# A change to a kernel

A Trainium2 kernel in raw Bass. Each change is traced through the code before it is run; then its result is given, and at the end why.

## The inputs

From the reference program:

~~~python
kernel_name = 'mk_gnn_resnorm_d1_gnn_r32_1f46d2'
_drawn_inputs = setup_inputs
def setup_inputs(seed: int=0):
    np.random.seed(seed)
    _w = jnp.asarray
    def _rec_inputs():
        import jax
        import jax.numpy as jnp
        _gk = jax.random.key(seed)
        x = -0.0003713 + 1 * jax.random.normal(jax.random.fold_in(_gk, 1), (50000, 128), jnp.float32)
        _s = jax.random.randint(jax.random.fold_in(_gk, 2), (25000,), 0, 50000, jnp.int32)
        _d = jax.random.randint(jax.random.fold_in(_gk, 3), (25000,), 0, 50000, jnp.int32)
        _loop = jnp.arange(50000, dtype=jnp.int32)
        src = jnp.concatenate([_s, _d, _loop])
        dst = jnp.concatenate([_d, _s, _loop])
        _o = jnp.argsort(dst, stable=True)
        src = src[_o]
        dst = dst[_o]
        return (x, src, dst)
    x, src, dst = _rec_inputs()
    def _L0_gnn_setup():
        import jax, jax.numpy as jnp
        import numpy as np
        NUM_NODES = 3125
        NUM_EDGES = 50000
        IN_DIM = 128
        OUT_DIM = 128
        key = jax.random.key(seed)
        k_x, k_e, k_ws, k_bs, k_wn, k_bn = jax.random.split(key, 6)
        bound = 1.0 / np.sqrt(IN_DIM)
        return {'x': jax.random.normal(k_x, (NUM_NODES, IN_DIM), dtype=jnp.float32), 'W_self': jax.random.uniform(k_ws, (OUT_DIM, IN_DIM), jnp.float32, -bound, bound), 'b_self': jax.random.uniform(k_bs, (OUT_DIM,), jnp.float32, -bound, bound), 'W_neigh': jax.random.uniform(k_wn, (OUT_DIM, IN_DIM), jnp.float32, -bound, bound), 'b_neigh': jax.random.uniform(k_bn, (OUT_DIM,), jnp.float32, -bound, bound), 'edge_index': jax.random.randint(k_e, (2, NUM_EDGES), 0, NUM_NODES, dtype=jnp.int64)}
    _L0_gnn_all = _L0_gnn_setup()
    _L0_gnn_in = {k: v for k, v in _L0_gnn_all.items() if k in ('W_self', 'b_self', 'W_neigh', 'b_neigh')}
    del _L0_gnn_all
    return {'x': x, 'src': src, 'dst': dst, 'L0_gnn_W_self': _L0_gnn_in['W_self'], 'L0_gnn_b_self': _L0_gnn_in['b_self'], 'L0_gnn_W_neigh': _L0_gnn_in['W_neigh'], 'L0_gnn_b_neigh': _L0_gnn_in['b_neigh']}
def setup_inputs(seed=0):
    import zlib
    import numpy as np
    out = dict(_drawn_inputs(seed))
    spreads = {}
    factors = {}
    for name, (base, spread) in spreads.items():
        noise = np.random.default_rng([zlib.crc32(name.encode()), seed]).standard_normal(out[name].shape)
        drawn = base * np.exp(spread * noise) if base else spread * noise
        out[name] = jnp.asarray(drawn.astype(out[name].dtype))
    for name, factor in factors.items():
        out[name] = (out[name] * factor).astype(out[name].dtype)
    return out
~~~

## The kernel

This version passes the check below. Parts that the changes do not touch are left out, as marked.

~~~python
import numpy as np
import concourse.bass as bass
from concourse import mybir
from contextlib import ExitStack
FP32 = mybir.dt.float32
BF16 = mybir.dt.bfloat16
INT32 = mybir.dt.int32
ALU = mybir.AluOpType
ACT = mybir.ActivationFunctionType
AXIS_X = mybir.AxisListType.X
P = 128
NODES, DIM, EDGES = 50000, 128, 100000
EPS = 1e-5
EDGE_ROWS = 125
EDGE_COLS = EDGES // EDGE_ROWS
BLOCK = 200
BLOCKS = EDGES // BLOCK
BLOCKS_PER_ROW = EDGE_COLS // BLOCK
# ... lines 19 to 22 left out
COLUMNS = 4
SPREAD = 99
ENTRIES = SPREAD * COLUMNS
WINDOW = 312
SHIFT_BITS = 8
# ... lines 28 to 33 stand in the diff
DEEP = 4
# ... lines 35 to 38 left out
PICK_AT = (0, 192, 472)
PICK = 800
LONGEST = WINDOW - P
LAP = 4096
# ... lines 43 to 48 left out
RING = 84
GATHER_SEMS = 8
SUM_BANKS = 3
LOAD = 4
GEN_EDGES = 125
# ... lines 54 to 60 left out
        def sb(name, shape, dtype=FP32):
            return ctx.enter_context(nc.sbuf_tensor(name, shape, dtype))
        def sem(name):
            return ctx.enter_context(nc.semaphore(name))
# ... lines 65 to 81 left out
def build_constants(nc, sb, sem, w_self, b_self, w_neigh, b_neigh):
    k = Constants()
# ... lines 84 to 90 stand in the diff
    k.wn = sb("wn", [P, DIM])
    k.wsum = sb("wsum", [P, DIM])
# ... lines 93 to 96 left out
    k.bs_row = sb("bs_row", [1, DIM])
    k.bn_row = sb("bn_row", [1, DIM])
    k.bias_row = sb("bias_row", [1, 2, DIM])
    k.bias_rest = sb("bias_rest", [1, 2, 2, DIM])
    k.bias_part = sb("bias_part", [1, 3, 2, DIM], BF16)
    k.bias = sb("bias", [BIAS_ROWS, TRIO, DIM], BF16)
    k.row0 = sb("row0", [P, P])
    k.is_row0 = sb("is_row0", [P, 1])
# ... lines 105 to 108 left out
def return_sems(k, sem):
    k.iotas = sem("iotas")
    k.weights_landed = sem("weights_landed")
    k.bn_landed = sem("bn_landed")
    k.consts_made = sem("consts_made")
    k.weights_turned = sem("weights_turned")
    k.weights_copied = sem("weights_copied")
    k.parts_made = sem("parts_made")
    k.parts_landed = sem("parts_landed")
def build_common_case(nc, ctx, k, x, src, dst, out):
    def sb(name, shape, dtype=FP32):
        return ctx.enter_context(nc.sbuf_tensor(name, shape, dtype))
    def sem(name):
        return ctx.enter_context(nc.semaphore(name))
# ... lines 123 to 160 stand in the diff
    chunk_dst = sb("chunk_dst", [P, ENTRIES])
    first_node = sb("first_node", [P, ENTRIES])
    local = sb("local", [P, ENTRIES])
# ... lines 164 to 170 stand in the diff
    expected = sb("expected", [1, TRIOS])
# ... lines 172 to 186 left out
    minus_mean = [sb(f"minus_mean{i}", [P, TRIO]) for i in range(DEEP)]
# ... lines 188 to 211 stand in the diff
    firsts_spread = sem("firsts_spread")
# ... lines 213 to 250 left out
    cleared_at = {lap_read_by(lap): lap for lap in range(LAPS - 1)}
# ... lines 252 to 270 stand in the diff
                sp.dma_start(x_in[tau % DEEP][0:tiles_of(tau)[1], 0:tiles_of(tau)[0], :], rows_of(x, tau)).then_inc(x_landed[tau % DEEP], 16)
# ... lines 272 to 277 left out
            def store_degrees(part, j0, j1):
                sp.wait_ge(degrees_done, part)
                for j in range(j0, j1):
                    sp.dma_start(degrees_dram[j * SPREAD * PARTS:(j + 1) * SPREAD * PARTS, :].rearrange("(p a) n -> p a n", a=PARTS),
                                 degrees[:, j, :].unsqueeze(1).to_broadcast([SPREAD, PARTS, P])).then_inc(degrees_stored, 16)
                sp.wait_ge(degrees_stored, 16 * j1)
            def store(tau):
                tiles, rows = tiles_of(tau)
                sp.wait_ge(result_done, tau + 1)
# ... lines 287 to 300 stand in the diff
                sp.dma_start(k.bias[TRIO * PARTS:BIAS_ROWS, q, :], k.bias_part[:, :, 1, :]).then_inc(k.parts_landed, 16)
# ... lines 302 to 314 left out
            for i in range(DEEP):
# ... lines 316 to 361 stand in the diff
                    pool.wait_ge(gathered[tau % GATHER_SEMS], gathers_upto(tau - GATHER_SEMS))
                if c >= RING:
                    pool.wait_ge(triples_summed, (c - RING) // TRIO + 2)
                nc.gpsimd.indirect_dma_start(ring[:, c % RING, :], None, x,
                                             bass.IndirectOffsetOnAxis(ap=chunk_src[:, c:c + 1], axis=0)
# ... lines 367 to 377 left out
        def _(dve):
            chain = [0]
            def link(ins):
                chain[0] += 1
# ... lines 382 to 509 stand in the diff
                dve.wait_ge(firsts_spread, part)
                link(v.tensor_copy(first_node[:, c0:c1], list_bank[:, 0:c1 - c0]))
                v.tensor_copy(offset_all[:, t0:t1], first_node[0:1, c0:c1:TRIO])
                v.tensor_tensor(carry[:, carry0:carry1], chunk_dst[:, carry0 * TRIO + TRIO - 1:carry1 * TRIO:TRIO],
                                first_node[:, (carry0 + 1) * TRIO:carry1 * TRIO + 1:TRIO], ALU.is_equal)
                link(v.tensor_tensor(local[:, c0:c1].rearrange("p (t q) -> p t q", q=TRIO),
                                     chunk_dst[:, c0:c1].rearrange("p (t q) -> p t q", q=TRIO),
                                     first_node[:, c0:c1:TRIO].unsqueeze(2).to_broadcast([P, t1 - t0, TRIO]), ALU.subtract))
# ... lines 518 to 527 stand in the diff
                dve.wait_ge(fields_turned, part)
                v.tensor_copy(chunk_src[:, c0:c1], list_bank[:, 0:c1 - c0]).then_inc(chunks_known, 1)
                v.tensor_copy(chunk_dst[:, c0:c1], list_bank[:, c1 - c0:2 * (c1 - c0)]).then_inc(chunks_known, 1)
# ... lines 531 to 536 stand in the diff
                firsts = first_node[0:1, 0:TRIOS * TRIO + 1]
                starts = firsts[:, 0:TRIOS * TRIO:TRIO]
                link(v.tensor_tensor(gap[:], firsts[:, 1:CHUNKS + 1], firsts[:, 0:CHUNKS], ALU.subtract))
                count(0, gap[:], LONGEST, ALU.is_gt)
                link(v.tensor_tensor(gap[:, 0:TRIOS - 1], firsts[:, 1:(TRIOS - 1) * TRIO:TRIO], starts[:, 0:TRIOS - 1], ALU.subtract))
                count(1, gap[:, 0:TRIOS - 1], SPANS[1][0], ALU.is_lt)
# ... lines 543 to 556 left out
                v.reduce_sum(checks[0:SPREAD, 3:4], kept_in_tile[:], AXIS_X).then_inc(checks_done, 1)
# ... lines 558 to 563 left out
            def build_picks(tau):
                if tau >= DEEP:
                    dve.wait_ge(triples_summed, tau - DEEP + 1)
                for c in chunks_of(tau):
                    q = c % TRIO
                    lo, hi = SPANS[q]
                    ins = v.tensor_scalar(pick[tau % DEEP][:, PICK_AT[q]:PICK_AT[q] + hi - lo], columns[:, lo:hi],
                                          local[:, c:c + 1], None, ALU.is_equal)
                ins.then_inc(pick_built, 1)
            def residual(tau):
# ... lines 574 to 578 left out
                v.scalar_tensor_tensor(y[tau % DEEP][0:rows, 0:tiles, :],
                                       h_bank[b][0:rows, 0:tiles * DIM].rearrange("p (q d) -> p q d", q=tiles), 0.0,
                                       x_in[tau % DEEP][0:rows, 0:tiles, :], ALU.max, ALU.add).then_inc(y_done, 1)
# ... lines 582 to 588 left out
            def statistics(tau):
# ... lines 590 to 592 left out
                for q in range(tiles):
                    ins = v.bn_stats(stats[b][0:rows, q, :], y[b][0:rows, q, :])
                ins.then_inc(stats_done, 1)
            def aggregate(tau):
# ... lines 597 to 599 left out
                for q in range(tiles):
                    ins = v.bn_aggr(mean_var[b][0:rows, q, :], stats[b][0:rows, q, :])
                ins.then_inc(mean_var_done, 1)
# ... lines 603 to 607 left out
            def scale_mean(tau):
# ... lines 609 to 611 left out
                v.scalar_tensor_tensor(minus_mean[b][0:rows, 0:tiles], mean_var[b][0:rows, 0:tiles, 0], -1.0,
                                       rstd[b][0:rows, 0:tiles], ALU.mult, ALU.mult).then_inc(norm_ready, 1)
            def later_lists(t):
# ... lines 615 to 629 left out
                    degrees_end(1, 2)
# ... lines 631 to 639 stand in the diff
                    degrees_start(2, COLUMNS)
# ... lines 641 to 654 stand in the diff
# ... lines 655 to 658 left out
            degrees_bits(0, 1, range(6, SHIFT_BITS))
# ... lines 660 to 681 left out
# ... lines 682 to 691 stand in the diff
            def turn_x(tau):
# ... lines 693 to 697 left out
                for q in range(tiles):
                    ins = nc.tensor.transpose(xt_bank[b][:, q * P:q * P + rows], x_in[tau % DEEP][0:rows, q, :], k.identity[0:rows, 0:rows])
                ins.then_inc(xt_turned, 1)
            def sum_chunks(tau):
# ... lines 702 to 709 left out
                for c in chunks:
                    q = c % TRIO
                    lo, hi = SPANS[q]
                    ins = mm(sums[:, lo:hi], ring[:, c % RING, :], pick[tau % DEEP][:, PICK_AT[q]:PICK_AT[q] + hi - lo],
                             start=(tau == 0 and q == 0), stop=(c == chunks[-1]), skip_group_check=True)
                ins.then_inc(triples_summed, 1)
            def products(tau):
# ... lines 717 to 726 left out
                for q in range(tiles):
                    h = h_bank[b][0:rows, q * DIM:q * DIM + DIM]
                    at = (tau * TRIO + q) * P % LAP
                    mm(h, x_t[b][:, q, 0:rows], k.wsum_t[:], start=False, stop=False)
                    ins = mm(h, sums_t[:, at:at + rows], k.wn_t[:], start=False, stop=(q == tiles - 1))
                ins.then_inc(h_done, 1)
            def turn_lists(part, j0, j1):
                pe.wait_ge(fields_done, part)
                for a in range(2):
                    for j in range(j0, j1):
                        at = (a * (j1 - j0) + j - j0) * SPREAD
                        ins = nc.tensor.transpose(list_bank[:, at:at + SPREAD], pair_value[:, a, j, :], k.identity[0:SPREAD, 0:SPREAD])
                ins.then_inc(fields_turned, 1)
            def spread_firsts(part, j0, j1):
                pe.wait_ge(chunks_known, 2 * part)
                mm(list_bank[:, 0:(j1 - j0) * SPREAD], k.row0[:], chunk_dst[:, j0 * SPREAD:j1 * SPREAD],
                   start=True, stop=True).then_inc(firsts_spread, 1)
            def later_lists(t):
                if t == 11:
                    turn_lists(2, 1, 2)
                if t == 13:
                    spread_firsts(2, 1, 2)
                if t == 39:
                    turn_lists(3, 2, COLUMNS)
                if t == 41:
                    spread_firsts(3, 2, COLUMNS)
            pe.wait_ge(k.weights_copied, 3)
            pe.wait_ge(k.parts_landed, 16 * 2 * TRIO)
            turn_lists(1, 0, 1)
            spread_firsts(1, 0, 1)
            turn_x(0)
            summed = 0
            for t in range(TRIOS):
# ... lines 760 to 767 left out
            mm(list_bank[0:1, 0:4], k.ones[:, 0:1], checks[:], start=True, stop=True).then_inc(checks_summed, 1)
        @block_.scalar
        def _(act):
            for i, w_t in enumerate((k.ws_t, k.wn_t, k.wsum_t)):
                act.wait_ge(k.weights_turned, i + 1)
                nc.scalar.copy(w_t[:], bank[3 + i][:, 0:P]).then_inc(k.weights_copied, 1)
# ... lines 774 to 780 left out
            def place_sums(tau):
                if tau % LOAD == 0:
                    load_offsets(tau)
                at = act.snap(held[tau % LOAD], min_val=0, max_val=LAP - 1)
# ... lines 785 to 797 left out
                nc.scalar.copy(sums_t[:, bass.ds(at, SPAN)], sum_bank[tau % SUM_BANKS][:, 0:SPAN]).then_inc(sums_placed, 1)
# ... lines 799 to 813 left out
            def normalise(tau):
# ... lines 815 to 819 left out
                for q in range(tiles):
                    ins = nc.scalar.activation(result[b][0:rows, q, :], y[b][0:rows, q, :], ACT.Identity,
                                               bias=minus_mean[b][0:rows, q:q + 1], scale=rstd[b][0:rows, q:q + 1])
                ins.then_inc(result_done, 1)
# ... lines 824 to 835 left out
def build_general_case(nc, ctx, k, x, src, dst, out):
    ROW = DIM + 4
    def sb(name, shape, dtype=FP32):
        return ctx.enter_context(nc.sbuf_tensor(name, shape, dtype))
    def sem(name):
        return ctx.enter_context(nc.semaphore(name))
# ... lines 842 to 905 left out
    with nc.Block() as block:
        @block.sync
        def _(sp):
            def program(sp):
                sp.dma_start(bs[:], k.inputs[1].rearrange("(a d) -> a d", a=1).partition_broadcast(P)).then_inc(bs_landed, 16)
# ... lines 911 to 914 left out
                with sp.Fori(0, GEN_STEPS, 1) as s:
                    edges = bass.ds(s * GEN_EDGES, GEN_EDGES)
                    sp.dma_start(dst_line[:], dst[edges].rearrange("(a e) -> a e", a=1).partition_broadcast(GEN_EDGES)).then_inc(step_landed, 16)
                    sp.dma_start(dst_own[:], dst[edges].rearrange("(e a) -> e a", a=1)).then_inc(step_landed, 16)
                    sp.dma_start(src_own[:], src[edges].rearrange("(e a) -> e a", a=1)).then_inc(step_landed, 16)
# ... lines 920 to 955 left out
                    def link(ins):
                        links[0] += 1
                        ins.then_inc(order, 1)
                        dve.wait_ge(order, s * EDGE_LINKS + links[0])
# ... lines 960 to 978 left out
                    def link(ins):
                        links[0] += 1
                        ins.then_inc(order, 1)
                        dve.wait_ge(order, n * TILE_LINKS + (GEN_STEPS * EDGE_LINKS + links[0]))
# ... lines 983 to 995 left out
        def _(pe):
            def program(pe):
                mm = nc.tensor.matmul
# ... lines 999 to 1038 left out
~~~

## The check

Each version is built for the chip and then run in the instruction-level simulator with its race detector on. The run must end, and the outputs must be finite and agree with the reference within bounds. A version can fail by a data race, a semaphore race, a deadlock, NaN or inf, wrong values, a read of memory that it has not written, or a refusal by the build. The simulator fills memory that was never written with NaN and refuses most reads of bytes that still belong to an earlier tile. The race detector takes semaphore waits and drains, with what follows from them, as order. Queue order serves between TensorE's matmuls and transposes, except in the row-tile case below; on another engine it does not order a compute instruction's write after an earlier compute instruction's read, whatever the distance. It also counts as data races, when nothing orders them, two engines on one PSUM bank and 32-partition quadrant, reads included; two matmuls from different row tiles of one tiling mode into one bank and quadrant; and two Pool instructions in which different Q7 cores both read or both write the same 16 partitions, the cores being counted from each operand's start partition. A wait on an engine's compute instruction covers its earlier compute instructions. Most reads of SBUF or PSUM bytes last written under another tensor's name are refused, padding included.

## Change 1, to the kernel above

~~~diff
--- before.py
+++ after.py
@@ -28,6 +28,7 @@
 HIGH_BITS = -(1 << 16)
 PAD = 400
 NO_NODE = 65535
+AT_ONCE = 2
 TRIO = 3
 TRIOS = -(-TILES // TRIO)
 FIRST_TRIOS = SPREAD // TRIO
@@ -84,7 +85,6 @@
     k.column = sb("column", [P, P])
     k.partition = sb("partition", [P, 1])
     k.identity = sb("identity", [P, P])
-    k.before = sb("before", [P, P])
     k.ones = sb("ones", [P, 1])
     k.eps = sb("eps", [P, 1])
     k.ws = sb("ws", [P, DIM])
@@ -123,38 +123,39 @@
     def scratch(name, shape, dtype):
         return nc.dram_tensor(name, shape, dtype, kind="Internal").ap()
     w_self, b_self, w_neigh, b_neigh = k.inputs
-    words_padded = scratch("words_padded", (EDGES + PAD, 1), INT32)
-    kept_upto_dram = scratch("kept_upto_dram", (BLOCKS, BLOCK), FP32)
-    ends_dram = scratch("ends_dram", (1, EDGE_ROWS * 2 * BLOCKS_PER_ROW), FP32)
+    src_padded = scratch("src_padded", (EDGES + PAD, 1), INT32)
+    dst_padded = scratch("dst_padded", (EDGES + PAD, 1), INT32)
     degrees_dram = scratch("degrees_dram", (ENTRIES * PARTS, P), BF16)
     edge_src = sb("edge_src", [EDGE_ROWS, EDGE_COLS], INT32)
     edge_dst = sb("edge_dst", [EDGE_ROWS, EDGE_COLS + 1], INT32)
     flag_a = sb("flag_a", [EDGE_ROWS, EDGE_COLS])
     flag_b = sb("flag_b", [EDGE_ROWS, EDGE_COLS])
-    kept_upto = sb("kept_upto", [EDGE_ROWS, EDGE_COLS])
-    dst_if_kept = sb("dst_if_kept", [EDGE_ROWS, EDGE_COLS], INT32)
-    edge_words = sb("edge_words", [EDGE_ROWS, EDGE_COLS], INT32)
-    pad_words = sb("pad_words", [1, PAD], INT32)
-    rows_before = sb("rows_before", [EDGE_ROWS, 1])
-    ends = sb("ends", [EDGE_ROWS, 2, BLOCKS_PER_ROW])
-    all_ends = sb("all_ends", [SPREAD, EDGE_ROWS, 2, BLOCKS_PER_ROW])
-    below = [sb(f"below{j}", [SPREAD, EDGE_ROWS * BLOCKS_PER_ROW]) for j in range(COLUMNS)]
+    pads = sb("pads", [1, 2, PAD], INT32)
+    end_dst = sb("end_dst", [1, BLOCKS], INT32)
+    end_at = sb("end_at", [1, BLOCKS])
+    ends = sb("ends", [1, 2, BLOCKS])
+    ones_row = sb("ones_row", [1, P])
+    below = [sb(f"below{j}", [SPREAD, BLOCKS]) for j in range(COLUMNS)]
+    dst_ahead = sb("dst_ahead", [SPREAD, COLUMNS, BLOCK])
+    rank_bound = sb("rank_bound", [SPREAD, COLUMNS])
     limit = sb("limit", [SPREAD, COLUMNS])
     counts = sb("counts", [SPREAD, 2, COLUMNS])
     block = sb("block", [SPREAD, 2, COLUMNS])
     block_index = sb("block_index", [SPREAD, 2, COLUMNS], INT32)
     in_block = sb("in_block", [SPREAD, 2, COLUMNS])
-    kept_block = sb("kept_block", [SPREAD, COLUMNS, BLOCK])
-    dst_block = sb("dst_block", [SPREAD, COLUMNS, BLOCK], INT32)
+    dst_block = sb("dst_block", [SPREAD, 2, COLUMNS, BLOCK], INT32)
     place = sb("place", [SPREAD, 2, COLUMNS])
     place_index = sb("place_index", [SPREAD, 2, COLUMNS], INT32)
     checks = sb("checks", [P, 4])
     check_sums = sb("check_sums", [1, 4])
     check_all = sb("check_all", [1, 1])
-    window = [sb(f"window{i}", [SPREAD, COLUMNS, WINDOW], INT32) for i in range(2)]
-    low = sb("low", [SPREAD, COLUMNS, WINDOW], INT32)
-    moves = sb("moves", [SPREAD, COLUMNS, WINDOW], INT32)
-    first_low = sb("first_low", [SPREAD, COLUMNS])
+    src_window = sb("src_window", [SPREAD, COLUMNS, WINDOW], INT32)
+    dst_window = sb("dst_window", [SPREAD, COLUMNS, WINDOW + 1], INT32)
+    tile_dst = sb("tile_dst", [SPREAD, COLUMNS, WINDOW + 1], INT32)
+    words = [sb(f"words{i}", [SPREAD, AT_ONCE, WINDOW], INT32) for i in range(2)]
+    flag = sb("flag", [SPREAD, AT_ONCE, WINDOW])
+    moves = sb("moves", [SPREAD, AT_ONCE, WINDOW], INT32)
+    first_dst = sb("first_dst", [SPREAD, COLUMNS])
     pair_field = sb("pair_field", [SPREAD, 2, COLUMNS, P], INT32)
     pair_value = sb("pair_value", [SPREAD, 2, COLUMNS, P])
     chunk_src = sb("chunk_src", [P, ENTRIES], INT32)
@@ -164,7 +165,6 @@
     carry = sb("carry", [P, TRIOS])
     offset_all = sb("offset_all", [1, ENTRIES // TRIO], INT32)
     offsets = sb("offsets", [1, ENTRIES // TRIO + LOAD], INT32)
-    tile_window = [sb(f"tile_window{i}", [SPREAD, COLUMNS, WINDOW], INT32) for i in range(2)]
     raw_at = sb("raw_at", [SPREAD, WINDOW])
     kept_in_tile = sb("kept_in_tile", [SPREAD, COLUMNS])
     degrees = sb("degrees", [SPREAD, COLUMNS, P], BF16)
@@ -188,24 +188,20 @@
     result = [sb(f"result{i}", [P, TRIO, DIM]) for i in range(DEEP)]
     bank = [ctx.enter_context(nc.psum_tensor(f"bank{i}", [P, 512], FP32)) for i in range(8)]
     sum_bank, xt_bank, h_bank, list_bank = bank[0:3], bank[3:5], bank[5:7], bank[7]
+    ends_bank = bank[0:2]
     edges_landed = sem("edges_landed")
     next_landed = sem("next_landed")
     next_set = sem("next_set")
     pads_set = sem("pads_set")
     padded_stored = sem("padded_stored")
-    row_counts = sem("row_counts")
-    rows_summed = sem("rows_summed")
-    upto_done = sem("upto_done")
-    upto_stored = sem("upto_stored")
-    ends_done = sem("ends_done")
-    ends_stored = sem("ends_stored")
     ends_landed = sem("ends_landed")
+    ends_known = sem("ends_known")
+    ends_spread = sem("ends_spread")
     blocks_found = sem("blocks_found")
     block_landed = [sem(f"block_landed{i}") for i in range(2 * COLUMNS)]
     places_found = sem("places_found")
     window_landed = [sem(f"window_landed{i}") for i in range(COLUMNS)]
     tile_window_landed = [sem(f"tile_window_landed{i}") for i in range(COLUMNS)]
-    words_done = sem("words_done")
     fields_done = sem("fields_done")
     fields_turned = sem("fields_turned")
     chunks_known = sem("chunks_known")
@@ -252,19 +248,19 @@
     with nc.Block() as block_:
         @block_.sync
         def _(sp):
-            sp.dma_start(edge_src[:], src.rearrange("(p e) -> p e", p=EDGE_ROWS)).then_inc(edges_landed, 16)
-            sp.dma_start(edge_dst[:, 0:EDGE_COLS], dst.rearrange("(p e) -> p e", p=EDGE_ROWS)).then_inc(edges_landed, 16)
-            sp.wait_ge(next_set, 1)
-            sp.dma_start(edge_dst[0:EDGE_ROWS - 1, EDGE_COLS:EDGE_COLS + 1],
-                         dst.rearrange("(p e) -> p e", p=EDGE_ROWS)[1:EDGE_ROWS, 0:1],
-                         allow_slow_non_contiguous=True).then_inc(next_landed, 16)
+            sp.dma_start(end_dst[:], dst.rearrange("(b e) -> b e", e=BLOCK)[:, BLOCK - 1:BLOCK].rearrange("b o -> o b"),
+                         allow_slow_non_contiguous=True).then_inc(ends_landed, 16)
+            for padded, edges in ((dst_padded, dst), (src_padded, src)):
+                sp.dma_start(padded[0:EDGES, :].rearrange("(p e) o -> p (e o)", p=EDGE_ROWS),
+                             edges.rearrange("(p e) -> p e", p=EDGE_ROWS)).then_inc(padded_stored, 16)
+            sp.wait_ge(pads_set, 2)
+            for a, padded in enumerate((src_padded, dst_padded)):
+                sp.dma_start(padded[EDGES:EDGES + PAD, :].rearrange("e o -> o e"), pads[:, a, :]).then_inc(padded_stored, 16)
             sp.dma_start(k.ws[:], w_self).then_inc(k.weights_landed, 16)
             sp.dma_start(k.wn[:], w_neigh).then_inc(k.weights_landed, 16)
             sp.dma_start(k.bs_row[:], b_self.rearrange("(a d) -> a d", a=1)).then_inc(k.weights_landed, 16)
             sp.dma_start(k.bn_row[:], b_neigh.rearrange("(a d) -> a d", a=1)).then_inc(k.weights_landed, 16)
             sp.dma_start(k.bn[:], b_neigh.rearrange("(a d) -> a d", a=1).partition_broadcast(P)).then_inc(k.bn_landed, 16)
-            sp.wait_ge(pads_set, 1)
-            sp.dma_start(words_padded[EDGES:EDGES + PAD, :].rearrange("e o -> o e"), pad_words[:]).then_inc(padded_stored, 16)
             def load_x(tau):
                 if tau >= DEEP:
                     sp.wait_ge(y_done, tau - DEEP + 1)
@@ -287,14 +283,12 @@
                 sp.dma_start(rows_of(out, tau), result[tau % DEEP][0:rows, 0:tiles, :]).then_inc(stored[tau % DEEP], 16)
             for tau in range(DEEP):
                 load_x(tau)
-            sp.wait_ge(ends_done, 1)
-            sp.dma_start(ends_dram[0, :].rearrange("(p w) -> p w", p=EDGE_ROWS), ends[:].rearrange("p a b -> p (a b)")).then_inc(ends_stored, 16)
-            sp.wait_ge(upto_done, 1)
-            sp.dma_start(kept_upto_dram.rearrange("(p b) e -> p (b e)", p=EDGE_ROWS), kept_upto[:]).then_inc(upto_stored, 16)
-            sp.wait_ge(ends_stored, 16)
-            sp.dma_start(all_ends[:].rearrange("p a b c -> p (a b c)"), ends_dram.partition_broadcast(SPREAD)).then_inc(ends_landed, 16)
-            sp.wait_ge(words_done, 1)
-            sp.dma_start(words_padded[0:EDGES, :].rearrange("(p e) o -> p (e o)", p=EDGE_ROWS), edge_words[:]).then_inc(padded_stored, 16)
+            sp.dma_start(edge_src[:], src.rearrange("(p e) -> p e", p=EDGE_ROWS)).then_inc(edges_landed, 16)
+            sp.dma_start(edge_dst[:, 0:EDGE_COLS], dst.rearrange("(p e) -> p e", p=EDGE_ROWS)).then_inc(edges_landed, 16)
+            sp.wait_ge(next_set, 1)
+            sp.dma_start(edge_dst[0:EDGE_ROWS - 1, EDGE_COLS:EDGE_COLS + 1],
+                         dst.rearrange("(p e) -> p e", p=EDGE_ROWS)[1:EDGE_ROWS, 0:1],
+                         allow_slow_non_contiguous=True).then_inc(next_landed, 16)
             sp.wait_ge(k.parts_made, 3)
             for q in range(TRIO):
                 sp.dma_start(k.bias[q * PARTS:(q + 1) * PARTS, q, :], k.bias_part[:, :, 0, :]).then_inc(k.parts_landed, 16)
@@ -316,46 +310,46 @@
                 sp.wait_ge(stored[i], 16 * len(range(i, TRIOS, DEEP)))
         @block_.gpsimd
         def _(pool):
-            def iota(out_, pattern, multiplier):
-                return nc.gpsimd.iota(out_, pattern, base=0, channel_multiplier=multiplier, allow_small_or_imprecise_dtypes=True)
+            def iota(out_, pattern, multiplier, base=0):
+                return nc.gpsimd.iota(out_, pattern, base=base, channel_multiplier=multiplier, allow_small_or_imprecise_dtypes=True)
+            iota(end_at[:], [[BLOCK, BLOCKS]], 0, BLOCK - 1).then_inc(k.iotas, 1)
+            iota(limit[:], [[P * SPREAD, COLUMNS]], P).then_inc(k.iotas, 1)
             iota(k.column[:], [[1, P]], 0).then_inc(k.iotas, 1)
             iota(k.partition[:], [[1, 1]], 1).then_inc(k.iotas, 1)
-            iota(limit[:], [[P * SPREAD, COLUMNS]], P).then_inc(k.iotas, 1)
+            iota(raw_at[:], [[1, WINDOW]], 0).then_inc(k.iotas, 1)
             iota(columns[:], [[1, SPAN]], 0).then_inc(k.iotas, 1)
-            iota(raw_at[:], [[1, WINDOW]], 0).then_inc(k.iotas, 1)
             iota(expected[:], [[TRIO * P, TRIOS]], 0).then_inc(k.iotas, 1)
             nc.gpsimd.memset(sums_t[:, 0:MARGIN], 0.0).then_inc(sums_cleared, 1)
             nc.gpsimd.memset(sums_t[:, LAP:LAP + MARGIN], 0.0).then_inc(sums_cleared, 1)
-            pool.wait_ge(upto_stored, 16)
-            def load_kept_blocks(js):
+            def load_blocks(a, js):
                 for j in js:
-                    nc.gpsimd.indirect_dma_start(kept_block[:, j, :], None, kept_upto_dram,
-                                                 bass.IndirectOffsetOnAxis(ap=block_index[:, 0, j:j + 1], axis=0)
-                                                 ).then_inc(block_landed[j], 16)
+                    nc.gpsimd.indirect_dma_start(dst_block[:, a, j, :], None, dst.rearrange("(b e) -> b e", e=BLOCK),
+                                                 bass.IndirectOffsetOnAxis(ap=block_index[:, a, j:j + 1], axis=0)
+                                                 ).then_inc(block_landed[a * COLUMNS + j], 16)
             def load_windows(js):
                 for j in js:
-                    nc.gpsimd.indirect_dma_start(window[0][:, j, :], None, words_padded,
-                                                 bass.IndirectOffsetOnAxis(ap=place_index[:, 0, j:j + 1], axis=0)
-                                                 ).then_inc(window_landed[j], 16)
+                    for mine, padded in ((dst_window, dst_padded), (src_window, src_padded)):
+                        nc.gpsimd.indirect_dma_start(mine[:, j, :], None, padded,
+                                                     bass.IndirectOffsetOnAxis(ap=place_index[:, 0, j:j + 1], axis=0)
+                                                     ).then_inc(window_landed[j], 16)
+            def load_tile_windows(js):
+                for j in js:
+                    nc.gpsimd.indirect_dma_start(tile_dst[:, j, :], None, dst_padded,
+                                                 bass.IndirectOffsetOnAxis(ap=place_index[:, 1, j:j + 1], axis=0)
+                                                 ).then_inc(tile_window_landed[j], 16)
             pool.wait_ge(blocks_found, 1)
-            load_kept_blocks([0])
-            pool.wait_ge(blocks_found, 2)
-            load_kept_blocks(range(1, COLUMNS))
-            pool.wait_ge(padded_stored, 32)
+            load_blocks(0, [0])
+            pool.wait_ge(padded_stored, 64)
             pool.wait_ge(places_found, 1)
             load_windows([0])
+            pool.wait_ge(blocks_found, 2)
+            load_blocks(0, range(1, COLUMNS))
             pool.wait_ge(blocks_found, 3)
-            for j in range(COLUMNS):
-                nc.gpsimd.indirect_dma_start(dst_block[:, j, :], None, dst.rearrange("(b e) -> b e", e=BLOCK),
-                                             bass.IndirectOffsetOnAxis(ap=block_index[:, 1, j:j + 1], axis=0)
-                                             ).then_inc(block_landed[COLUMNS + j], 16)
+            load_blocks(1, range(COLUMNS))
             pool.wait_ge(places_found, 2)
+            load_tile_windows(range(COLUMNS))
+            pool.wait_ge(places_found, 3)
             load_windows(range(1, COLUMNS))
-            pool.wait_ge(places_found, 3)
-            for j in range(COLUMNS):
-                nc.gpsimd.indirect_dma_start(tile_window[0][:, j, :], None, words_padded,
-                                             bass.IndirectOffsetOnAxis(ap=place_index[:, 1, j:j + 1], axis=0)
-                                             ).then_inc(tile_window_landed[j], 16)
             def gather(c):
                 tau = c // TRIO
                 if c % TRIO == 0 and tau >= GATHER_SEMS:
@@ -382,128 +376,115 @@
                 ins.then_inc(dve_order, 1)
                 dve.wait_ge(dve_order, chain[0])
             v = nc.vector
+            v.memset(pads[:, 0, :], 0).then_inc(pads_set, 1)
+            v.memset(pads[:, 1, :], NODES).then_inc(pads_set, 1)
             v.memset(edge_dst[:, EDGE_COLS:EDGE_COLS + 1], NO_NODE).then_inc(next_set, 1)
-            v.memset(pad_words[:], NODES + 1).then_inc(pads_set, 1)
+            v.memset(ones_row[:], 1.0)
+            dve.wait_ge(k.iotas, 4)
+            v.tensor_scalar(k.identity[:], k.column[:], k.partition[:, 0:1], None, ALU.is_equal).then_inc(k.consts_made, 1)
+            link(v.tensor_scalar(k.is_row0[:], k.partition[:], 0.0, None, ALU.is_equal))
+            v.tensor_scalar(k.row0[:], k.column[:], 0.0, k.is_row0[:, 0:1], ALU.mult, ALU.add)
+            dve.wait_ge(ends_landed, 16)
+            v.tensor_tensor(ends[:, 0, :], end_at[:], end_dst[:], ALU.subtract).then_inc(ends_known, 1)
+            v.tensor_copy(ends[:, 1, :], end_dst[:]).then_inc(ends_known, 1)
             v.memset(k.ones[:], 1.0)
             v.memset(k.eps[:], EPS)
             v.memset(checks[:], 0.0)
             for i in range(DEEP):
                 v.memset(degrees_t[i][:], 1.0)
             link(v.memset(k.bias[:], 0.0))
-            dve.wait_ge(k.iotas, 2)
-            v.tensor_scalar(k.before[:], k.column[:], k.partition[:, 0:1], None, ALU.is_gt)
-            v.tensor_scalar(k.identity[:], k.column[:], k.partition[:, 0:1], None, ALU.is_equal).then_inc(k.consts_made, 1)
-            link(v.tensor_scalar(k.is_row0[:], k.partition[:], 0.0, None, ALU.is_equal))
-            link(v.tensor_scalar(k.row0[:], k.column[:], 0.0, k.is_row0[:, 0:1], ALU.mult, ALU.add))
-            dve.wait_ge(edges_landed, 32)
-            v.tensor_tensor(flag_a[:], edge_src[:], edge_dst[:, 0:EDGE_COLS], ALU.not_equal)
-            dve.wait_ge(next_landed, 16)
-            link(v.tensor_tensor(flag_b[:], edge_dst[:, 1:EDGE_COLS + 1], edge_dst[:, 0:EDGE_COLS], ALU.is_equal))
-            link(v.tensor_tensor(flag_b[:], flag_a[:], flag_b[:], ALU.max))
-            v.tensor_tensor_scan(kept_upto[:], flag_b[:], flag_b[:], 0.0, ALU.add, ALU.max).then_inc(row_counts, 1)
-            dve.wait_ge(rows_summed, 1)
-            link(v.tensor_copy(rows_before[:], list_bank[0:EDGE_ROWS, 0:1]))
-            link(v.tensor_copy(checks[0:EDGE_ROWS, 2:3], kept_upto[:, EDGE_COLS - 1:EDGE_COLS]))
-            v.tensor_scalar(kept_upto[:], kept_upto[:], rows_before[:, 0:1], None, ALU.add).then_inc(upto_done, 1)
-            dve.wait_ge(upto_done, 1)
-            v.tensor_copy(ends[:, 0, :], kept_upto[:, BLOCK - 1:EDGE_COLS:BLOCK])
-            v.tensor_copy(ends[:, 1, :], edge_dst[:, BLOCK - 1:EDGE_COLS:BLOCK]).then_inc(ends_done, 1)
-            link(v.scalar_tensor_tensor(dst_if_kept[:], edge_dst[:, 0:EDGE_COLS], 1.0, flag_b[:], ALU.add, ALU.mult))
-            v.scalar_tensor_tensor(edge_words[:], edge_src[:], 16, dst_if_kept[:], ALU.logical_shift_left, ALU.bitwise_or).then_inc(words_done, 1)
-            dve.wait_ge(k.weights_landed, 64)
-            v.tensor_tensor(k.wsum[:], k.ws[:], k.wn[:], ALU.add).then_inc(k.consts_made, 1)
-            v.tensor_copy(k.bias_row[:, 0, :], k.bn_row[:])
-            link(v.tensor_tensor(k.bias_row[:, 1, :], k.bs_row[:], k.bn_row[:], ALU.add))
-            v.tensor_copy(k.bias_part[:, 0, :, :], k.bias_row[:]).then_inc(k.parts_made, 1)
-            dve.wait_ge(k.parts_made, 1)
-            link(v.tensor_tensor(k.bias_rest[:, 0, :, :], k.bias_row[:], k.bias_part[:, 0, :, :], ALU.subtract))
-            v.tensor_copy(k.bias_part[:, 1, :, :], k.bias_rest[:, 0, :, :]).then_inc(k.parts_made, 1)
-            dve.wait_ge(k.parts_made, 2)
-            link(v.tensor_tensor(k.bias_rest[:, 1, :, :], k.bias_rest[:, 0, :, :], k.bias_part[:, 1, :, :], ALU.subtract))
-            v.tensor_copy(k.bias_part[:, 2, :, :], k.bias_rest[:, 1, :, :]).then_inc(k.parts_made, 1)
-            link(v.tensor_tensor(flag_a[:], edge_dst[:, 1:EDGE_COLS + 1], edge_dst[:, 0:EDGE_COLS], ALU.is_lt))
-            v.reduce_sum(checks[0:EDGE_ROWS, 0:1], flag_a[:], AXIS_X)
-            dve.wait_ge(ends_landed, 16)
-            dve.wait_ge(k.iotas, 6)
             def find_blocks(a, j0, j1):
                 for j in range(j0, j1):
-                    ins = v.tensor_scalar(below[j][:].rearrange("p (a b) -> p a b", a=EDGE_ROWS), all_ends[:, :, a, :],
+                    ins = v.tensor_scalar(below[j][:], ends_bank[a][0:SPREAD, 0:BLOCKS],
                                           limit[:, j:j + 1], 0.0, (ALU.is_le, ALU.is_lt)[a], ALU.add, accum_out=counts[:, a, j:j + 1])
                 link(ins)
                 link(v.tensor_scalar(block[:, a, j0:j1], counts[:, a, j0:j1], float(BLOCKS - 1), None, ALU.min))
                 v.tensor_copy(block_index[:, a, j0:j1], block[:, a, j0:j1]).then_inc(blocks_found, 1)
-            def find_places(a, j0, j1):
+            def find_rank_places(j0, j1):
                 for j in range(j0, j1):
-                    dve.wait_ge(block_landed[a * COLUMNS + j], 16)
-                    ins = v.tensor_scalar(below[j][:, 0:BLOCK], (kept_block, dst_block)[a][:, j, :], limit[:, j:j + 1], 0.0,
-                                          (ALU.is_le, ALU.is_lt)[a], ALU.add, accum_out=in_block[:, a, j:j + 1])
+                    dve.wait_ge(block_landed[j], 16)
+                v.tensor_tensor(dst_ahead[:, j0:j1, :], dst_block[:, 0, j0:j1, :],
+                                raw_at[:, 0:BLOCK].unsqueeze(1).to_broadcast([SPREAD, j1 - j0, BLOCK]), ALU.subtract)
+                link(v.scalar_tensor_tensor(rank_bound[:, j0:j1], block[:, 0, j0:j1], float(BLOCK), limit[:, j0:j1], ALU.mult, ALU.subtract))
+                for j in range(j0, j1):
+                    ins = v.tensor_scalar(below[j][:, 0:BLOCK], dst_ahead[:, j, :], rank_bound[:, j:j + 1], 0.0,
+                                          ALU.is_ge, ALU.add, accum_out=in_block[:, 0, j:j + 1])
                 link(ins)
-                link(v.scalar_tensor_tensor(place[:, a, j0:j1], block[:, a, j0:j1], float(BLOCK), in_block[:, a, j0:j1], ALU.mult, ALU.add))
-                v.tensor_copy(place_index[:, a, j0:j1], place[:, a, j0:j1]).then_inc(places_found, 1)
+                link(v.scalar_tensor_tensor(place[:, 0, j0:j1], block[:, 0, j0:j1], float(BLOCK), in_block[:, 0, j0:j1], ALU.mult, ALU.add))
+                v.tensor_scalar(place_index[:, 0, j0:j1], place[:, 0, j0:j1], -1.0, None, ALU.add).then_inc(places_found, 1)
+            def find_tile_places(j0, j1):
+                for j in range(j0, j1):
+                    dve.wait_ge(block_landed[COLUMNS + j], 16)
+                    ins = v.tensor_scalar(below[j][:, 0:BLOCK], dst_block[:, 1, j, :], limit[:, j:j + 1], 0.0,
+                                          ALU.is_lt, ALU.add, accum_out=in_block[:, 1, j:j + 1])
+                link(ins)
+                link(v.scalar_tensor_tensor(place[:, 1, j0:j1], block[:, 1, j0:j1], float(BLOCK), in_block[:, 1, j0:j1], ALU.mult, ALU.add))
+                v.tensor_copy(place_index[:, 1, j0:j1], place[:, 1, j0:j1]).then_inc(places_found, 1)
+            dve.wait_ge(ends_spread, 1)
             find_blocks(0, 0, 1)
             find_blocks(0, 1, COLUMNS)
-            find_places(0, 0, 1)
+            find_rank_places(0, 1)
+            dve.wait_ge(ends_spread, 2)
             find_blocks(1, 0, COLUMNS)
-            find_places(0, 1, COLUMNS)
             def pack_start(j0, j1):
-                js = slice(j0, j1)
+                js, at = slice(j0, j1), slice(0, j1 - j0)
                 for j in range(j0, j1):
-                    dve.wait_ge(window_landed[j], 16)
-                link(v.tensor_scalar(low[:, js, :], window[0][:, js, :], 0xFFFF, None, ALU.bitwise_and))
-                link(v.tensor_copy(first_low[:, js], low[:, js, 0]))
+                    dve.wait_ge(window_landed[j], 32)
+                v.tensor_tensor(flag[:, at, :], dst_window[:, js, 1:WINDOW + 1], dst_window[:, js, 0:WINDOW], ALU.is_equal)
+                link(v.tensor_copy(first_dst[:, js], dst_window[:, js, 0]))
                 for j in range(j0, j1):
-                    ins = v.tensor_scalar(moves[:, j, :], low[:, j, :], first_low[:, j:j + 1], 0.0, ALU.subtract, ALU.max)
+                    ins = v.scalar_tensor_tensor(moves[:, j - j0, :], dst_window[:, j, 0:WINDOW], first_dst[:, j:j + 1], flag[:, j - j0, :],
+                                                 ALU.subtract, ALU.mult)
                 link(ins)
-                link(v.scalar_tensor_tensor(window[1][:, js, :], window[0][:, js, :], HIGH_BITS, moves[:, js, :],
-                                            ALU.bitwise_and, ALU.bitwise_or))
-            def shift_select(two, js, bit):
+                link(v.scalar_tensor_tensor(words[1][:, at, :], src_window[:, js, :], 16, moves[:, at, :],
+                                            ALU.logical_shift_left, ALU.bitwise_or))
+            def shift_select(j0, j1, bit):
+                js = slice(0, j1 - j0)
                 step = 1 << bit
                 old, new = 1 - bit % 2, bit % 2
                 put = min(WINDOW, P + (1 << SHIFT_BITS) - 2 * step)
                 read = min(WINDOW, put + step)
-                link(v.tensor_scalar(moves[:, js, 0:read], two[old][:, js, 0:read], 31 - bit, 31,
+                link(v.tensor_scalar(moves[:, js, 0:read], words[old][:, js, 0:read], 31 - bit, 31,
                                      ALU.logical_shift_left, ALU.arith_shift_right))
-                link(v.scalar_tensor_tensor(two[new][:, js, 0:put], moves[:, js, 0:put], -1, two[old][:, js, 0:put],
+                link(v.scalar_tensor_tensor(words[new][:, js, 0:put], moves[:, js, 0:put], -1, words[old][:, js, 0:put],
                                             ALU.bitwise_xor, ALU.bitwise_and))
-            def shift_move(two, js, bit):
+            def shift_move(j0, j1, bit):
+                js = slice(0, j1 - j0)
                 step = 1 << bit
                 old, new = 1 - bit % 2, bit % 2
                 put = min(WINDOW, P + (1 << SHIFT_BITS) - 2 * step)
                 read = min(WINDOW, put + step)
-                link(v.copy_predicated(two[new][:, js, 0:read - step], moves[:, js, step:read], two[old][:, js, step:read]))
+                link(v.copy_predicated(words[new][:, js, 0:read - step], moves[:, js, step:read], words[old][:, js, step:read]))
             def pack_bits(j0, j1, bits):
                 for bit in bits:
-                    shift_select(window, slice(j0, j1), bit)
-                    shift_move(window, slice(j0, j1), bit)
+                    shift_select(j0, j1, bit)
+                    shift_move(j0, j1, bit)
             def pack_end(j0, j1):
-                js = slice(j0, j1)
-                final = window[1 - SHIFT_BITS % 2]
-                v.tensor_scalar(pair_field[:, 0, js, :], final[:, js, 0:P], 16, None, ALU.logical_shift_right)
-                link(v.tensor_scalar(pair_field[:, 1, js, :], final[:, js, 0:P], 0xFFFF, None, ALU.bitwise_and))
+                js, at = slice(j0, j1), slice(0, j1 - j0)
+                final = words[1 - SHIFT_BITS % 2]
+                v.tensor_scalar(pair_field[:, 0, js, :], final[:, at, 0:P], 16, None, ALU.logical_shift_right)
+                link(v.tensor_scalar(pair_field[:, 1, js, :], final[:, at, 0:P], 0xFFFF, None, ALU.bitwise_and))
                 for j in range(j0, j1):
-                    v.tensor_scalar(pair_value[:, 1, j, :], pair_field[:, 1, j, :], first_low[:, j:j + 1], -1.0, ALU.add, ALU.add)
+                    v.tensor_scalar(pair_value[:, 1, j, :], pair_field[:, 1, j, :], first_dst[:, j:j + 1], None, ALU.add)
                 v.tensor_copy(pair_value[:, 0, js, :], pair_field[:, 0, js, :]).then_inc(fields_done, 1)
             def degrees_start(j0, j1):
-                js = slice(j0, j1)
+                js, at = slice(j0, j1), slice(0, j1 - j0)
                 for j in range(j0, j1):
                     dve.wait_ge(tile_window_landed[j], 16)
-                v.tensor_scalar(low[:, js, :], tile_window[0][:, js, :], 0xFFFF, None, ALU.bitwise_and)
-                link(v.tensor_scalar(moves[:, js, :], tile_window[0][:, js, :], 16, None, ALU.logical_shift_right))
-                v.tensor_scalar(low[:, js, :], low[:, js, :], 0.0, None, ALU.is_equal)
+                v.tensor_tensor(flag[:, at, :], tile_dst[:, js, 1:WINDOW + 1], tile_dst[:, js, 0:WINDOW], ALU.not_equal)
                 for j in range(j0, j1):
-                    ins = v.scalar_tensor_tensor(tile_window[0][:, j, :], moves[:, j, :], limit[:, j:j + 1], raw_at[:], ALU.subtract, ALU.subtract)
+                    ins = v.scalar_tensor_tensor(moves[:, j - j0, :], tile_dst[:, j, 0:WINDOW], limit[:, j:j + 1], raw_at[:], ALU.subtract, ALU.subtract)
                 link(ins)
-                link(v.scalar_tensor_tensor(tile_window[1][:, js, :], tile_window[0][:, js, :], -1.0, low[:, js, :], ALU.mult, ALU.mult))
+                link(v.scalar_tensor_tensor(words[1][:, at, :], moves[:, at, :], -1.0, flag[:, at, :], ALU.mult, ALU.mult))
             def degrees_bits(j0, j1, bits):
-                for bit in bits:
-                    shift_select(tile_window, slice(j0, j1), bit)
-                    shift_move(tile_window, slice(j0, j1), bit)
+                pack_bits(j0, j1, bits)
             def degrees_end(j0, j1):
                 js = slice(j0, j1)
-                final = tile_window[1 - SHIFT_BITS % 2]
-                v.reduce_max(kept_in_tile[:, js], final[:, js, 0:P], AXIS_X)
-                v.tensor_copy(degrees[:, js, 0:1], final[:, js, 0:1])
-                link(v.tensor_tensor(degrees[:, js, 1:P], final[:, js, 1:P], final[:, js, 0:P - 1], ALU.subtract))
+                at = slice(0, j1 - j0)
+                final = words[1 - SHIFT_BITS % 2]
+                v.reduce_max(kept_in_tile[:, js], final[:, at, 0:P], AXIS_X)
+                v.tensor_copy(degrees[:, js, 0:1], final[:, at, 0:1])
+                link(v.tensor_tensor(degrees[:, js, 1:P], final[:, at, 1:P], final[:, at, 0:P - 1], ALU.subtract))
                 dve.sem_inc(degrees_done, 1)
             def spread_lists(part, t0, t1, carry0, carry1):
                 c0, c1 = t0 * TRIO, t1 * TRIO
@@ -518,10 +499,17 @@
                 link(v.scalar_tensor_tensor(local[:, carry0 * TRIO + TRIO - 1:carry1 * TRIO:TRIO], carry[:, carry0:carry1], float(LAP),
                                             local[:, carry0 * TRIO + TRIO - 1:carry1 * TRIO:TRIO], ALU.mult, ALU.add))
                 v.tensor_scalar(offsets[:, t0:t1], offset_all[:, t0:t1], LAP - 1, None, ALU.bitwise_and).then_inc(offsets_known, 1)
+            dve.wait_ge(k.weights_landed, 64)
+            v.tensor_tensor(k.wsum[:], k.ws[:], k.wn[:], ALU.add).then_inc(k.consts_made, 1)
+            v.tensor_copy(k.bias_row[:, 0, :], k.bn_row[:])
+            link(v.tensor_tensor(k.bias_row[:, 1, :], k.bs_row[:], k.bn_row[:], ALU.add))
+            v.tensor_copy(k.bias_part[:, 0, :, :], k.bias_row[:]).then_inc(k.parts_made, 1)
             pack_start(0, 1)
-            pack_bits(0, 1, range(0, 4))
-            find_places(1, 0, COLUMNS)
-            pack_bits(0, 1, range(4, SHIFT_BITS))
+            pack_bits(0, 1, range(0, 3))
+            find_tile_places(0, COLUMNS)
+            pack_bits(0, 1, range(3, 5))
+            find_rank_places(1, COLUMNS)
+            pack_bits(0, 1, range(5, SHIFT_BITS))
             pack_end(0, 1)
             def take_lists(part, j0, j1):
                 c0, c1 = j0 * SPREAD, j1 * SPREAD
@@ -531,6 +519,21 @@
                 dve.wait_ge(chunks_known, 2 * part)
             take_lists(1, 0, 1)
             spread_lists(1, 0, FIRST_TRIOS, 0, FIRST_TRIOS - 1)
+            dve.wait_ge(k.parts_made, 1)
+            link(v.tensor_tensor(k.bias_rest[:, 0, :, :], k.bias_row[:], k.bias_part[:, 0, :, :], ALU.subtract))
+            v.tensor_copy(k.bias_part[:, 1, :, :], k.bias_rest[:, 0, :, :]).then_inc(k.parts_made, 1)
+            dve.wait_ge(k.parts_made, 2)
+            link(v.tensor_tensor(k.bias_rest[:, 1, :, :], k.bias_rest[:, 0, :, :], k.bias_part[:, 1, :, :], ALU.subtract))
+            v.tensor_copy(k.bias_part[:, 2, :, :], k.bias_rest[:, 1, :, :]).then_inc(k.parts_made, 1)
+            def check_edges():
+                dve.wait_ge(edges_landed, 32)
+                dve.wait_ge(next_landed, 16)
+                v.tensor_tensor(flag_a[:], edge_src[:], edge_dst[:, 0:EDGE_COLS], ALU.is_equal)
+                link(v.tensor_tensor(flag_b[:], edge_dst[:, 1:EDGE_COLS + 1], edge_dst[:, 0:EDGE_COLS], ALU.not_equal))
+                link(v.tensor_tensor(flag_b[:], flag_a[:], flag_b[:], ALU.mult))
+                v.reduce_sum(checks[0:EDGE_ROWS, 2:3], flag_b[:], AXIS_X)
+                link(v.tensor_tensor(flag_a[:], edge_dst[:, 1:EDGE_COLS + 1], edge_dst[:, 0:EDGE_COLS], ALU.is_lt))
+                link(v.reduce_sum(checks[0:EDGE_ROWS, 0:1], flag_a[:], AXIS_X))
             def check():
                 def count(column, values, bound, how):
                     link(v.tensor_scalar(unused[:, 0:values.shape[1]], values, float(bound), 0.0, how, ALU.add, accum_out=faults[:, column:column + 1]))
@@ -631,9 +634,9 @@
                 if t == 20:
                     pack_start(2, COLUMNS)
                 if 21 <= t < 37 and t % 2:
-                    shift_select(window, slice(2, COLUMNS), (t - 21) // 2)
+                    shift_select(2, COLUMNS, (t - 21) // 2)
                 if 21 <= t < 37 and t % 2 == 0:
-                    shift_move(window, slice(2, COLUMNS), (t - 21) // 2)
+                    shift_move(2, COLUMNS, (t - 21) // 2)
                 if t == 37:
                     pack_end(2, COLUMNS)
                 if t == 38:
@@ -641,14 +644,16 @@
                 if t == 39:
                     take_lists(3, 2, COLUMNS)
                 if 39 <= t < 55 and t % 2:
-                    shift_select(tile_window, slice(2, COLUMNS), (t - 39) // 2)
+                    shift_select(2, COLUMNS, (t - 39) // 2)
                 if 39 <= t < 55 and t % 2 == 0:
-                    shift_move(tile_window, slice(2, COLUMNS), (t - 39) // 2)
+                    shift_move(2, COLUMNS, (t - 39) // 2)
                 if t == 41:
                     spread_lists(3, 2 * FIRST_TRIOS, ENTRIES // TRIO, 2 * FIRST_TRIOS - 1, TRIOS - 1)
                 if t == 55:
                     degrees_end(2, COLUMNS)
                 if t == 60:
+                    check_edges()
+                if t == 65:
                     check()
             build_picks(0)
             degrees_start(0, 1)
@@ -682,10 +687,9 @@
         @block_.tensor
         def _(pe):
             mm = nc.tensor.matmul
-            pe.wait_ge(k.consts_made, 1)
-            pe.wait_ge(row_counts, 1)
-            mm(list_bank[0:EDGE_ROWS, 0:1], k.before[0:EDGE_ROWS, 0:EDGE_ROWS], kept_upto[:, EDGE_COLS - 1:EDGE_COLS],
-               start=True, stop=True).then_inc(rows_summed, 1)
+            for a in range(2):
+                pe.wait_ge(ends_known, a + 1)
+                mm(ends_bank[a][0:SPREAD, 0:BLOCKS], ones_row[0:1, 0:SPREAD], ends[:, a, :], start=True, stop=True).then_inc(ends_spread, 1)
             pe.wait_ge(k.consts_made, 2)
             for i, w in enumerate((k.ws, k.wn, k.wsum)):
                 nc.tensor.transpose(bank[3 + i][:, 0:P], w[:], k.identity[:]).then_inc(k.weights_turned, 1)
~~~

### Trace

1. The diff in order.
   - Constants: adds `AT_ONCE = 2`, drops `k.before`.
   - Buffers: `src_padded` and `dst_padded` replace the word arrays. New are `pads`, `end_dst`, `end_at`, `ones_row`, `dst_ahead`, `rank_bound`, `src_window`, `dst_window`, `tile_dst`, shared `words`, `flag` and `first_dst`. `ends_bank` aliases banks 0 and 1.
   - Semaphores: `ends_known` and `ends_spread` are added; six are removed, with `words_done`.
   - SP: loads block ends, copies src/dst to DRAM, stores pads, loads edges later.
   - Pool: `iota` order changes, seven increments; gathers are reordered.
   - DVE: rank search by `i - dst`, new packing, `parts_made` 2 and 3 moved, `check_edges` added.
   - `later_lists`: uses the shared `words`.
   - PE: two broadcast matmuls replace the row count.

2. Does the rank search find the same edges? In the common case each node drops the last edge of its run, so edge i has `i - dst[i]` kept edges before it. The last i with value <= limit is the kept edge of that rank. The code counts blocks with end value <= limit, then counts `dst - r >= 200*block - limit` and subtracts 1. For limit 0, edge 0 has value 0, so the place is at least 0. A middle limit of 12800 gives the last edge with value 12800, which is kept since the next value is greater. For limit 50048 all 500 blocks count, `block` is 499, `in_block` 200, place 99999. A 313-wide `dst_window` ends before 100312, inside 100400. Its element 0 is the dropped self-loop and the next is a pad with shift 50000 - 49999 = 1, which lands on index 0. The values agree.

3. Do the shared `words` get overwritten while live? Bit 0 goes from `words[1]` to `words[0]`, and bit 7 from `words[0]` to `words[1]`; `final` is `words[1]`. `pack_end` links its second read, which covers the first. For columns 2 and 3, `pack_end` is at t=37 and the next start comes after it. `find_tile_places` and `find_rank_places` between bits touch `below`, not `words`. Slices are 1 or 2 wide, within `AT_ONCE`. The order for column 1 is in left-out lines; nothing printed conflicts.

4. `ends_bank`: 500 fp32 columns are 2000 bytes, inside one 2 KiB bank. `ones_row` is set before `ends_known` rises on the same engine. DVE waits for `ends_spread` 1, then 2. Could `sum_chunks` hit stale bits in bank 1? Tau 0 starts bank 0 with `start=True`. Later tau reuse banks 0 to 2, so clearing must come in the omitted lines before the loop; those lines are left out. No printed line shows a fault.

5. The `iota` counts: `end_at` is 1, `limit` 2, `column` 3, `partition` 4, `raw_at` 5, `columns` 6, `expected` 7. DVE now waits only for 4, and the old `dve.wait_ge(k.iotas, 6)` is gone. `find_rank_places` reads `raw_at` after `dve.wait_ge(block_landed[j], 16)`. That DMA is issued by Pool after the iota, but a DMA increment is not an increment by a Pool instruction. Whether the detector counts the earlier iota as covered is not settled by the printed rules. This remains a possible race, on `raw_at` and similarly on `columns` in `build_picks(0)`.

6. Front chain of SP and Pool. `padded_stored` needs 64: two array copies and two pad stores, the latter after `pads_set` 2 from DVE's first memsets. Pool takes `blocks_found` 1, then 64, then `places_found` 1, issues both windows for j=0 (32 in total), then `blocks_found` 2 and 3, then `places_found` 2 (tile) and 3 (rank). DVE gives them as rank(0,1), tile, rank(1,4), in that order. `block_landed[4..7]` is issued before `find_tile_places` needs it, and `block_landed[1..3]` earlier still. This part advances without a cycle.

7. PE start: `ends_known` 1 and 2, then `consts_made` 2. Identity gives 1; `wsum` gives 2 once `weights_landed` is 64, before `pack_start`. The transposes run, ACT copies three, and `weights_copied` reaches 3. Next PE executes `pe.wait_ge(k.parts_landed, 16 * 2 * TRIO)`, that is 96, before `turn_lists(1, 0, 1)`.

8. Who raises `parts_landed` to 96? SP runs `sp.wait_ge(k.parts_made, 3)`, then stores two pieces for each of three q, 6 times 16 = 96. Who makes `parts_made` 3? DVE makes 1 before `pack_start(0, 1)`. The increments to 2 and 3 now stand after `take_lists(1, 0, 1)` and `spread_lists(1, 0, FIRST_TRIOS, 0, FIRST_TRIOS - 1)`. Before the change all three preceded the block search.

9. Can DVE pass `take_lists(1, ...)`? It runs `dve.wait_ge(fields_turned, part)` with part 1. The printed increment of `fields_turned` is at the end of PE's `turn_lists`, whose first call stands after the wait for 96. PE holds at 0 of 96, SP holds at `parts_made` 1 of 3, and DVE holds at `fields_turned` 0 of 1. `spread_lists` would wait in the same way for `firsts_spread` 1, also from PE beyond that wait. Could the queue reorder this? These are blocking waits in each engine's own stream, so the later increments are not reached. The cycle is closed, whatever the timings.

10. Remaining places: `check_edges` writes `checks` at t=60 and `check` writes it at t=65, with links between. Mixed int and fp32 operands on DVE are arithmetic except for the shift/or, which has `src_window` and `moves` both int32. `find_blocks` reads PSUM from VectorE as its only tensor input, which is legal. The `ends_landed`, `edges_landed` and `next_landed` waits match their increments.

11. Weighing: the `raw_at` access of step 5 is possible but depends on how Pool-issued DMA order is counted. The cycle PE → SP → DVE → PE of steps 7 to 9 is certain on every schedule, before the main loop. The expected result is a run that does not end.

Verdict before the run: it deadlocks (chance of passing: 3 in 100).

### Result

The version failed with a data race.

~~~text
RaceCondition: Single-core race (core 0)
READ(raw_at) without proper synchronization with prior op WRITE(raw_at) which is Pool instruction #10, but this READ is only synchronized with Pool instructions through #9.
Prior Instruction I-872 :  PL Iota out=[dt.float32@raw_at_set:[[312, 99], [1, 312]]] pattern=[[1, 312]] base=0 channel_multiplier=0  update:S[iotas]++1
Current Instruction I-2587 : DVE TensorTensor wait:S[block_landed0]>=16 out=[dt.float32@dst_ahead_set:[[800, 99], [1, 200]]] in=[dt.int32@dst_block_set:[[1600, 99], [1, 200]], dt.float32@raw_at_set:[[312, 99], [1, 200]]] op=AluOpType.subtract 
~~~

## Trying a fix

Step 5 names this race: Pool #10 is the `raw_at` iota, the fifth increment, while `dve.wait_ge(k.iotas, 4)` covers only through #9. `block_landed0` adds no Pool order. A repair must count all seven iotas; separately, the cycle of steps 7 to 9 must open.

~~~diff
--- before.py
+++ after.py
@@ -421,4 +421,5 @@
                 link(v.scalar_tensor_tensor(place[:, 1, j0:j1], block[:, 1, j0:j1], float(BLOCK), in_block[:, 1, j0:j1], ALU.mult, ALU.add))
                 v.tensor_copy(place_index[:, 1, j0:j1], place[:, 1, j0:j1]).then_inc(places_found, 1)
+            dve.wait_ge(k.iotas, 7)
             dve.wait_ge(ends_spread, 1)
             find_blocks(0, 0, 1)
@@ -756,7 +757,7 @@
                     spread_firsts(3, 2, COLUMNS)
             pe.wait_ge(k.weights_copied, 3)
-            pe.wait_ge(k.parts_landed, 16 * 2 * TRIO)
             turn_lists(1, 0, 1)
             spread_firsts(1, 0, 1)
+            pe.wait_ge(k.parts_landed, 16 * 2 * TRIO)
             turn_x(0)
             summed = 0
~~~

The count 7 covers `raw_at`, `columns` and `expected`, and no Pool iota waits on the Vector engine. Both list steps on PE now precede the `parts_landed` wait, so DVE reaches `parts_made` 3 and SP can store the bias. Neither list step reads `k.bias`; the wait still stands before `turn_x(0)` and the loop. The risk lies in left-out lines, chiefly those sharing `words` for column 1. A pass is likely. Chance of passing: 85 in 100.

The patched version passed the check.

The run confirms the patched version, which was not run on a chip. The patch cures the race, and the moved PE wait opens the cycle, though no run tested that hunk alone. "A repair must count all seven iotas" asks more than the reported race needs: a wait for 5 orders `raw_at`, and 6 also `columns`. The reader of `expected` stands in left-out lines, so whether anything needs the count of 7 is not shown. The wait for 7 also holds `find_blocks(0, 0, 1)` behind all seven iotas, though of them it reads only `limit`.

## Why change 1 failed

Between two engines the check takes only waits and drains, with what follows from them, as order. A gather's completion speaks for that DMA, not for a Pool compute instruction queued ahead of it, since no wait before the gather's issue covers the iota. Before the change, `raw_at` was also the fifth iota, and the deleted `dve.wait_ge(k.iotas, 6)` covered it.

On a chip, the Trainium skill's pages do not state that the order is guaranteed. The Trainium skill's GPSIMD page says consecutive Pool instructions are no barrier between Q7 cores, and the completion semaphore gates only what waits on it. Whether 312 elements would still be unwritten after the gather's long round trip is not run, so actual harm is unclear.

The trace in hindsight. Step 5 found the pair, counted `raw_at` as fifth against a wait for 4, and noted the removed wait for 6. It then left the matter as "not settled by the printed rules", although the rules printed under the check settle it.

Step 11 then called this race merely possible and ranked the deadlock first. The missing order is the same on every schedule, and DVE reaches `find_rank_places(0, 1)` well before `take_lists(1, 0, 1)`, where the cycle closes. The race is therefore met first.

The cycle of steps 7 to 9 is read correctly from the code, but no run shows it.

To carry over. When a change reorders an engine's setup instructions or removes a wait on their semaphore, recount which of them each remaining wait covers. Do not count the completion of a DMA that the engine issued later, unless a wait or drain ahead of its issue covers them. Of two faults that one engine meets, place first the one that comes earlier in its stream.
